# A change to a kernel

A Trainium2 kernel in raw Bass. Each change is traced through the code before it is run; then its result is given, and at the end why.

## The inputs

From the reference program:

~~~python
kernel_name = 'mk_gnn_resnorm_d2_gnn_r8_fb1a2a'
~~~

The reference program's inputs, by name, type and shape:

~~~text
x: float32 [12500, 128]
src: int32 [400000]
dst: int32 [400000]
edge_attr_64: float32 [400000, 64]
L0_gnn_W: float32 [128, 128]
L0_gnn_b: float32 [128]
L1_gnn_W: float32 [128, 128]
L1_gnn_att_src: float32 [128]
L1_gnn_att_dst: float32 [128]
L1_gnn_bias: float32 [128]
L1_gnn_We: float32 [64, 128]
L1_gnn_be: float32 [128]
~~~

## The kernel

This version passes the check below. Parts that the changes do not touch are left out, as marked.

~~~python
from contextlib import ExitStack
import concourse.bass as bass
from concourse import mybir
F32 = mybir.dt.float32
BF16 = mybir.dt.bfloat16
I32 = mybir.dt.int32
ALU = mybir.AluOpType
ACT = mybir.ActivationFunctionType
AX_X = mybir.AxisListType.X
# ... lines 10 to 23 stand in the diff
def after(eng, sem, count):
    if isinstance(count, int) and count <= 0:
        return
    eng.wait_ge(sem, count)
def ticks(eng, total, unroll, lag, emit):
    whole = total // unroll
    for t in range(unroll):
        emit(0, t)
    with eng.Fori(1, whole) as i:
        for u in range(unroll):
            emit(i, u)
    for t in range(whole * unroll, total + lag):
        emit(t // unroll, t % unroll)
def live(i, u, unroll, lag, total):
    return not isinstance(i, int) or 0 <= unroll * i + u - lag < total
def build(nc, x, src, dst, w0, b0, w1, att_src, att_dst, bias, out):
# ... lines 40 to 45 stand in the diff
    NP = NC * P
    G = E // GE + NB
    G = cdiv(G, U) * U
# ... lines 49 to 56 stand in the diff
    def step_rows(t, s):
        return t[bass.ds(s * (STEP * P), STEP * P), :].rearrange("(q p) f -> p q f", p=P)
    with ExitStack() as ctx:
        def sb(name, shape, dt=F32, to=ctx):
            return to.enter_context(nc.sbuf_tensor(name, shape, dt))
        def psum(name, shape, dt=F32, to=ctx):
            return to.enter_context(nc.psum_tensor(name, shape, dt))
        def sem(name):
            return ctx.enter_context(nc.semaphore(name))
        def sems(name, n):
            return [sem(f"{name}{k}") for k in range(n)]
        iota_row = sb("iota_row", [P, P])
        iota_bf = sb("iota_bf", [P, P], BF16)
        iota_part = sb("iota_part", [P, 1])
        trash = sb("trash", [P, 1])
        ident = sb("ident", [P, P])
        before = sb("before", [P, P])
        upto = sb("upto", [P, P])
        ones = sb("ones", [P, P])
# ... lines 76 to 80 left out
        node3 = sb("node3", [P, NC, 3])
        s_load = sems("s_load_", 2)
        s_iota = sem("s_iota")
        s_const = sem("s_const")
        s_cast = sem("s_cast")
        s_edges_out = sem("s_edges_out")
        s_zero = sem("s_zero")
        s_zero_out = sem("s_zero_out")
        s_bits = sem("s_bits")
        s_split = sem("s_split")
# ... lines 91 to 105 stand in the diff
            zeros = sb("zeros", [P, 25 * D], F32, ph)
            ps_hist = psum("ps_hist", [P, NB], F32, ph)
            with nc.Block() as block:
                @block.sync
# ... lines 110 to 121 stand in the diff
                    rows = NP + P
                    chunk = 25 * P
                    n = 0
                    for k in range(COPIES):
                        for r in range(0, rows, chunk):
                            m = min(chunk, rows - r)
# ... lines 128 to 138 left out
                def _(dve):
                    dve.wait_ge(s_iota, 3)
                    nc.vector.tensor_copy(iota_row[:, :], int_row[:, :]).then_inc(s_const, 1)
                    nc.vector.tensor_copy(iota_bf[:, :], int_row[:, :]).then_inc(s_const, 1)
                    nc.vector.tensor_copy(iota_part[:, :], int_part[:, :]).then_inc(s_const, 1)
                    nc.vector.tensor_copy(block_base[:, :], int_base[:, :]).then_inc(s_const, 1)
                    nc.vector.memset(ones[:, :], 1.0).then_inc(s_const, 1)
# ... lines 146 to 176 stand in the diff
                def _(pe):
                    def count(i, u):
                        b = HB * i + u
# ... lines 180 to 186 stand in the diff
                        last.then_inc(s_counted, 1)
                    for t in range(HB):
                        count(0, t)
                    with pe.Fori(1, BATCHES // HB - 1) as i:
                        for u in range(HB):
# ... lines 192 to 212 left out
        GW = 512
        GPARTS = cdiv(G, GW)
        edge_tab = sb("edge_tab", [P, 4 * G])
# ... lines 216 to 218 left out
        with ExitStack() as ph:
# ... lines 220 to 235 left out
            with nc.Block() as block:
# ... lines 237 to 240 left out
                def _(sp):
# ... lines 242 to 244 left out
                    def load(i, u):
# ... lines 246 to 254 left out
                        else:
                            sp.dma_start(xs[:, u, :, :], step_rows(x, s)).then_inc(s_x[u], 16)
                    ticks(sp, STEPS, 2, 0, load)
                @block.tensor
                def _(pe):
                    pe.matmul(ps_cnt[0:NB, 0:1], hist[:, 0:NB], ones[:, 0:1], start=True, stop=True).then_inc(s_cnt, 1)
# ... lines 261 to 270 left out
                    def step(i, u):
                        s = 2 * i + u
                        if live(i, u, 2, 0, STEPS):
                            last = isinstance(i, int) and s == STEPS - 1
                            pe.wait_ge(s_x[u], 16 * (i + 1) + (16 if last and TAIL // P else 0))
# ... lines 276 to 291 left out
                def _(act):
                    act.wait_ge(s_deg, 1)
                    nc.scalar.activation(root[:, :], dis[:, :], ACT.Sqrt).then_inc(s_sqrt, 1)
                    def copy(i, u):
                        s = 2 * i + u
                        act.wait_ge(s_xt, s + 1)
                        after(act, s_xw, s - 1)
                        nc.scalar.copy(xT[:, u, :], ps_xt[u][:, :]).then_inc(s_xtc, 1)
                    ticks(act, STEPS, 2, 0, copy)
                @block.vector
                def _(dve):
                    nc.vector.tensor_scalar(dis[:, :], hist[:, :], 1.0, None, ALU.add).then_inc(s_deg, 1)
                    dve.wait_ge(s_cnt, 1)
# ... lines 305 to 321 stand in the diff
                    nc.vector.tensor_scalar(past[0:NB, :], gf[0:NB, :], ng[0:NB, 3:4], None,
                                            ALU.is_ge).then_inc(s_past, 1)
                    nc.vector.tensor_scalar(edge_base[0:1, :], gf[0:1, :], float(GE), None,
                                            ALU.mult).then_inc(s_past, 1)
                    dve.wait_ge(s_past, 2)
                    for c in range(GPARTS):
                        w = min(GW, G - c * GW)
                        at = slice(c * GW, c * GW + w)
                        dve.wait_ge(s_tab, 2 * c + 1)
                        nc.vector.tensor_copy(group_block[0:1, at], ps_tab[0:1, 0:w]).then_inc(s_tabc, 1)
                        dve.wait_ge(s_tab, 2 * c + 2)
                        nc.vector.tensor_tensor(edge_base[0:1, at], edge_base[0:1, at], ps_tab[0:1, 0:w],
                                                ALU.add).then_inc(s_tabc, 1)
# ... lines 335 to 341 left out
                    def scale(i, u):
                        s = 2 * i + u
                        dve.wait_ge(s_xw, s + 1)
                        nc.vector.tensor_tensor(xb[:, u, :, :], ps_xw[u][:, :, :],
                                                b0_bc[:, None, :].broadcast_to([P, STEP, D]), ALU.add).then_inc(s_xb, 1)
                        dve.wait_ge(s_xb, s + 1)
                        nc.vector.tensor_tensor(
                            y[:, bass.ds(s * (STEP * P), STEP * P)].rearrange("p (q f) -> p q f", f=D), xb[:, u, :, :],
                            dis[:, bass.ds(s * STEP, STEP)].unsqueeze(2).broadcast_to([P, STEP, D]),
                            ALU.mult).then_inc(s_y, 1)
# ... lines 352 to 357 left out
                    for t in range(LAST // 2 * 2 - 2, LAST - 1):
                        scale(t // 2, t % 2)
                    dve.wait_ge(s_xt, LAST - 1)
                    nc.vector.memset(xs[:, LAST % 2, :, :], 0.0).then_inc(s_xpad, 1)
                    for t in range(LAST - 1, STEPS):
                        scale(t // 2, t % 2)
        s_row = sems("s_row_", U)
# ... lines 365 to 371 stand in the diff
        s_mixc = sem("s_mixc")
        s_msg = sem("s_msg")
        s_msgc = sem("s_msgc")
        s_saved = sem("s_saved")
        s_scat = sems("s_scat_", COPIES)
        H = U // 2
# ... lines 378 to 393 stand in the diff
            with nc.Block() as block:
                @block.sync
                def _(sp):
                    def load(i, u):
# ... lines 398 to 421 stand in the diff
                            pe.wait_ge(s_oh, 2 * CHUNKS * t)
                            after(pe, s_mixc, t - 2)
                            for j in range(CHUNKS):
                                m = pe.matmul(ps_mix[v][:, j * P:(j + 1) * P], oh[:, v, j, :], same[:, v, j, :],
                                              start=True, stop=True)
                            m.then_inc(s_mix, 1)
                        if live(i, u, U, 2, G):
# ... lines 429 to 431 left out
                            after(pe, s_msgc, t - 3)
                            for j in range(CHUNKS):
                                m = pe.matmul(ps_msg[v][:, j, :], mix[:, v, j * P:(j + 1) * P],
                                              y[:, bass.ds(b * P, P)], start=True, stop=True)
                            m.then_inc(s_msg, 1)
# ... lines 437 to 473 stand in the diff
                    def tick(i, u):
                        t = U * i + u
                        if live(i, u, U, 0, G):
# ... lines 477 to 498 stand in the diff
                            k = (CHUNKS * u + j) % COPIES
                            after(pool, s_scat[k], 16 * at_pair(i, u))
                            pool.nop(nofuse=True)
                            pool.indirect_dma_start(sums[k], bass.IndirectOffsetOnAxis(idx[:, v, j:j + 1], 0),
                                                    msg[:, v, j, :], None, compute_op=ALU.add).then_inc(s_scat[k], 16)
                    ticks(pool, G, U, 0, tick)
                    for k in range(COPIES):
                        pool.wait_ge(s_scat[k], 16 * (G * CHUNKS // COPIES))
# ... lines 507 to 511 left out
        s_wcat = sem("s_wcat")
# ... lines 513 to 523 left out
        s_node = sem("s_node")
# ... lines 525 to 527 left out
        with ExitStack() as ph:
# ... lines 529 to 531 left out
            wcat = sb("wcat", [P, D + 2], F32, ph)
# ... lines 533 to 542 left out
            hxs = sb("hxs", [P, 2, STEP, HX], F32, ph)
            ps_t = [psum(f"ps_t{k}", [P, STEP * P], F32, ph) for k in range(2)]
            ps_h = [psum(f"ps_h{k}", [P, 2, 512], F32, ph) for k in range(2)]
            with nc.Block() as block:
# ... lines 547 to 571 left out
                def _(act):
                    act.wait_ge(s_wt, 1)
                    nc.scalar.copy(w1t[:, :], ps_t[0][:, 0:D]).then_inc(s_wtc, 1)
                    def step(i, u):
                        s = 2 * i + u
                        if live(i, u, 2, 0, STEPS):
                            act.wait_ge(s_ag, STEP * (s + 1))
                            nc.scalar.activation(rt[:, u, :], mv[:, u, :, 1], ACT.Sqrt, bias=eps[:, 0:1]).then_inc(s_rt, 1)
                        if live(i, u, 2, 1, STEPS):
# ... lines 581 to 583 left out
                            nc.scalar.copy(x1T[:, v, :], ps_t[v][:, :]).then_inc(s_x1tc, 1)
                            act.wait_ge(s_h, s)
                            if not isinstance(i, int) or s - 1 >= 2:
                                act.wait_ge(s_out1[v], 32 * (i if u else i - 1) if not isinstance(i, int)
                                            else 32 * ((s - 1) // 2))
                                after(act, s_hx1, s - 2)
                            nc.scalar.copy(hxs[:, v, :, :].rearrange("p (a q) f -> p a (q f)", a=2),
                                           ps_h[v][:, :, 0:2 * HX]).then_inc(s_hxc, 1)
                            act.wait_ge(s_hx1, s)
                            act.dma_start(step_rows(hx, s - 1), hxs[:, v, :, :]).then_inc(s_out1[v], 16)
                            act.dma_start(step_rows(x1_dram, s - 1), x1[:, v, :, :]).then_inc(s_out1[v], 16)
                    ticks(act, STEPS, 2, 1, step)
                    act.wait_ge(s_out1[0], 32 * cdiv(STEPS, 2))
                    act.wait_ge(s_out1[1], 32 * (STEPS // 2))
                @block.tensor
                def _(pe):
                    pe.wait_ge(s_wl[0], 16)
                    pe.transpose(ps_t[0][:, 0:D], w1_sb[:, :], ident[:, :]).then_inc(s_wt, 1)
# ... lines 602 to 604 left out
                    pe.matmul(ps_h[0][:, 0, 0:2], w1t[:, :], att[:, :], start=True, stop=True).then_inc(s_wa, 1)
                    pe.wait_ge(s_wcat, 2)
                    def step(i, u):
# ... lines 608 to 614 left out
                        if live(i, u, 2, 1, STEPS):
# ... lines 616 to 619 left out
                            for q in range(STEP):
                                m = pe.matmul(ps_h[v][:, q // 2, q % 2 * HX:q % 2 * HX + HX],
                                              x1T[:, v, q * P:(q + 1) * P], wcat[:, :], start=True, stop=True)
                            m.then_inc(s_h, 1)
                    ticks(pe, STEPS, 2, 1, step)
                @block.vector
                def _(dve):
                    nc.vector.memset(eps[:, :], EPS)
# ... lines 628 to 638 stand in the diff
                        nc.vector.tensor_copy(
                            acc[:, bass.ds(s * (STEP * (P + 1)), STEP * (P + 1))].rearrange("p (q f) -> p q f", f=P + 1),
                            hxs[:, v, :, 0:D + 1]).then_inc(s_node, 1)
                    def step(i, u):
                        s = 2 * i + u
                        if live(i, u, 2, 0, STEPS):
# ... lines 645 to 649 left out
                            nc.vector.tensor_tensor(r0, cs[:, u, 0, :], cs[:, u, 1, :], ALU.add).then_inc(s_sum, 1)
                            nc.vector.tensor_tensor(r1, cs[:, u, 2, :], cs[:, u, 3, :], ALU.add).then_inc(s_sum, 1)
                            dve.wait_ge(s_sum, 3 * s + 2)
                            nc.vector.tensor_tensor(r0, r0, r1, ALU.add).then_inc(s_sum, 1)
                            dve.wait_ge(s_sum, 3 * s + 3)
                            nc.vector.tensor_tensor(r1, r0, y[:, bass.ds(s * (STEP * P), STEP * P)],
                                                    ALU.add).then_inc(s_res, 1)
                            dve.wait_ge(s_res, 3 * s + 1)
                            nc.vector.tensor_tensor(r0q, r1q, dis[:, bass.ds(s * STEP, STEP)].unsqueeze(2).broadcast_to(
                                [P, STEP, D]), ALU.mult).then_inc(s_res, 1)
                            dve.wait_ge(s_res, 3 * s + 2)
                            nc.vector.tensor_tensor(r1, r0, xs[:, u, :], ALU.add).then_inc(s_res, 1)
# ... lines 662 to 675 left out
                            for q in range(STEP):
                                nc.vector.tensor_scalar(x1[:, u, q, :], r1q[:, q, :], mv[:, u, q, 0:1], ri[:, u, q:q + 1],
                                                        ALU.subtract, ALU.mult).then_inc(s_x1n, 1)
# ... lines 679 to 682 left out
                    with dve.Fori(1, (STEPS - 1) // 2) as i:
                        for u in range(2):
                            step(i, u)
                    nc.vector.memset(xs[:, (STEPS - 1) % 2, :], 0.0).then_inc(s_pad0, 1)
# ... lines 687 to 712 stand in the diff
        s_acc = sem("s_acc")
# ... lines 714 to 728 stand in the diff
                @block.gpsimd
                def _(pool):
                    def tick(i, u):
                        t = U * i + u
# ... lines 733 to 741 left out
                def _(act):
                    def tick(i, u):
                        t = U * i + u
                        if live(i, u, U, 0, G):
                            v = u % 2
                            act.wait_ge(s_mask, CHUNKS * (t + 1))
# ... lines 748 to 770 stand in the diff
                def _(pe):
                    def tick(i, u):
# ... lines 773 to 803 stand in the diff
                            for j in range(CHUNKS):
# ... lines 805 to 851 stand in the diff
                    ticks(dve, G, U, LA, tick)
        s_bias = sem("s_bias")
        s_rd = sem("s_rd")
        s_xin = sems("s_xin_", 2)
# ... lines 856 to 862 left out
        with ExitStack() as ph:
# ... lines 864 to 873 left out
            with nc.Block() as block:
                @block.sync
                def _(sp):
                    sp.dma_start(bias_bc[:, :], bias.rearrange("(o f) -> o f", o=1).broadcast_to([P, D])
                                 ).then_inc(s_bias, 16)
                    def load(i, u):
                        s = 2 * i + u
                        after(sp, s_o, 3 * (s - 1))
                        sp.dma_start(xs[:, u, :, :], step_rows(x1_dram, s)).then_inc(s_xin[u], 16)
                    ticks(sp, STEPS, 2, 0, load)
                @block.scalar
                def _(act):
                    def root(i, u):
                        s = 2 * i + u
                        act.wait_ge(s_oa, STEP * (s + 1))
                        nc.scalar.activation(rt[:, u, :], mv[:, u, :, 1], ACT.Sqrt, bias=eps[:, 0:1]).then_inc(s_ort, 1)
# ... lines 890 to 900 left out
                    act.wait_ge(s_store[1], 16 * (STEPS // 2))
# ... lines 902 to 956 left out
~~~

## The check

Each version is built for the chip and then run in the instruction-level simulator with its race detector on. The run must end, and the outputs must be finite and agree with the reference within bounds. A version can fail by a data race, a semaphore race, a deadlock, NaN or inf, wrong values, a read of memory that it has not written, or a refusal by the build. The simulator fills memory that was never written with NaN and refuses most reads of bytes that still belong to an earlier tile.

## Change 1, to the kernel above

~~~diff
--- before.py
+++ after.py
@@ -10,14 +10,15 @@
 P = 128
 CHUNKS = 2
 GE = CHUNKS * P
-U = 6
+U = 8
 COPIES = 4
 STEP = 4
-MASKED = -1e36
+MASKED = 1e36
 SLOPE = 0.2
 EPS = 1e-5
-HT = 5
-HB = 5
+TINY = 2.0 ** -12
+HT = 4
+HB = 4
 HX = P + 2
 def cdiv(a, b):
     return -(-a // b)
@@ -40,6 +41,7 @@
     N, D = x.shape
     E = src.shape[0]
     ET = E // P
+    ETP = cdiv(ET, HT * HB) * HT * HB
     NB = cdiv(N, P)
     STEPS = cdiv(NB + 1, STEP)
     NC = STEPS * STEP
@@ -49,8 +51,7 @@
     EP = E + GE
     TAIL = N - (STEPS - 1) * STEP * P
     assert D == P and E % P == 0 and NB < P and 0 < TAIL < STEP * P
-    assert (ET // HT) % HB == 0 and ET % HT == 0
-    edges = nc.dram_tensor("edges", (EP, 2), F32, kind="Internal").ap()
+    edges = nc.dram_tensor("edges", (2, EP, 2), BF16, kind="Internal").ap()
     sums = [nc.dram_tensor(f"sums{k}", (NP + P, D), F32, kind="Internal").ap() for k in range(COPIES)]
     hx = nc.dram_tensor("hx", (NP, HX), F32, kind="Internal").ap()
     x1_dram = nc.dram_tensor("x1_dram", (NP, D), F32, kind="Internal").ap()
@@ -91,15 +92,17 @@
         s_onehot = sem("s_onehot")
         s_counted = sem("s_counted")
         s_hist = sem("s_hist")
-        BATCHES = ET // HT
+        BATCHES = ETP // HT
         with ExitStack() as ph:
             src_i = sb("src_i", [P, ET], I32, ph)
             dst_i = sb("dst_i", [P, ET], I32, ph)
-            bits = sb("bits", [P, 2, ET], I32, ph)
-            lohi = sb("lohi", [P, 2, ET], F32, ph)
-            pairs = sb("pairs", [P, ET, 2], F32, ph)
-            pad_pairs = sb("pad_pairs", [1, GE, 2], F32, ph)
-            onehots = sb("onehots", [P, HB, HT, P + NB], BF16, ph)
+            bits = sb("bits", [P, 3, ET], I32, ph)
+            lohi = sb("lohi", [P, 2, ETP], BF16, ph)
+            parts = sb("parts", [P, 2, ET, 2], BF16, ph)
+            pad_parts = sb("pad_parts", [1, 2, GE, 2], BF16, ph)
+            iota_rep = sb("iota_rep", [P, P, HT], BF16, ph)
+            onehots = sb("onehots", [P, HB, P + NB, HT], BF16, ph)
+            earlier = sb("earlier", [P, P], F32, ph)
             int_row = sb("int_row", [P, P], I32, ph)
             int_part = sb("int_part", [P, 1], I32, ph)
             int_base = sb("int_base", [P, NC], I32, ph)
@@ -110,12 +113,13 @@
                 def _(sp):
                     sp.dma_start(dst_i[:, :], dst.rearrange("(p t) -> p t", p=P)).then_inc(s_load[0], 16)
                     sp.dma_start(src_i[:, :], src.rearrange("(p t) -> p t", p=P)).then_inc(s_load[1], 16)
-                    sp.wait_ge(s_cast, 4)
-                    sp.dma_start(edges[0:E, :].rearrange("(p t) c -> p (t c)", p=P),
-                                 pairs[:, :, :].rearrange("p t c -> p (t c)")).then_inc(s_edges_out, 16)
-                    sp.dma_start(edges[E:EP, :].rearrange("(o t) c -> o (t c)", o=1),
-                                 pad_pairs[:, :, :].rearrange("p t c -> p (t c)")).then_inc(s_edges_out, 16)
-                    sp.wait_ge(s_edges_out, 32)
+                    sp.wait_ge(s_cast, 8)
+                    for k in range(2):
+                        sp.dma_start(edges[k, 0:E, :].rearrange("(p t) c -> p (t c)", p=P),
+                                     parts[:, k, :, :].rearrange("p t c -> p (t c)")).then_inc(s_edges_out, 16)
+                        sp.dma_start(edges[k, E:EP, :].rearrange("(o t) c -> o (t c)", o=1),
+                                     pad_parts[:, k, :, :].rearrange("p t c -> p (t c)")).then_inc(s_edges_out, 16)
+                    sp.wait_ge(s_edges_out, 64)
                 @block.scalar
                 def _(act):
                     act.wait_ge(s_zero, 1)
@@ -146,31 +150,46 @@
                     nc.vector.memset(hist[:, :], 0.0).then_inc(s_const, 1)
                     dve.wait_ge(s_const, 6)
                     nc.vector.tensor_scalar(trash[:, :], iota_part[:, :], float(NP), None, ALU.add).then_inc(s_const, 1)
-                    for tile, op in ((ident, ALU.is_equal), (before, ALU.is_lt), (upto, ALU.is_ge)):
+                    for tile, op in ((ident, ALU.is_equal), (earlier, ALU.is_lt), (upto, ALU.is_ge)):
                         nc.vector.tensor_scalar(tile[:, :], iota_row[:, :], iota_part[:, 0:1], None, op).then_inc(s_const, 1)
+                    dve.wait_ge(s_const, 10)
+                    nc.vector.tensor_scalar(before[:, :], earlier[:, :], TINY, 1.0, ALU.mult, ALU.add).then_inc(s_const, 1)
+                    nc.vector.tensor_copy(iota_rep[:, :, :], iota_row[:, :].unsqueeze(2).broadcast_to([P, P, HT])
+                                          ).then_inc(s_const, 1)
                     dve.wait_ge(s_load[0], 16)
                     nc.vector.tensor_scalar(bits[:, 0, :], dst_i[:, :], P - 1, None, ALU.bitwise_and).then_inc(s_bits, 1)
                     nc.vector.tensor_scalar(bits[:, 1, :], dst_i[:, :], P.bit_length() - 1, None,
                                             ALU.arith_shift_right).then_inc(s_bits, 1)
+                    nc.vector.memset(lohi[:, :, ET:ETP], float(P)).then_inc(s_split, 1)
                     dve.wait_ge(s_bits, 2)
-                    nc.vector.tensor_copy(lohi[:, :, :], bits[:, :, :]).then_inc(s_split, 1)
-                    nc.vector.tensor_copy(pairs[:, :, 1], dst_i[:, :]).then_inc(s_cast, 1)
-                    dve.wait_ge(s_load[1], 16)
-                    nc.vector.tensor_copy(pairs[:, :, 0], src_i[:, :]).then_inc(s_cast, 1)
-                    nc.vector.memset(pad_pairs[:, :, 0], float(N)).then_inc(s_cast, 1)
-                    nc.vector.memset(pad_pairs[:, :, 1], float(2 * NP)).then_inc(s_cast, 1)
-                    dve.wait_ge(s_split, 1)
+                    nc.vector.tensor_copy(lohi[:, :, 0:ET], bits[:, 0:2, :]).then_inc(s_split, 1)
+                    dve.wait_ge(s_const, 12)
+                    dve.wait_ge(s_split, 2)
                     def onehot(i, u):
                         b = HB * i + u
                         after(dve, s_counted, b - HB + 1)
-                        for j in range(HT):
-                            t = b * HT + j
-                            nc.vector.tensor_scalar(onehots[:, u, j, 0:P], iota_bf[:, :], lohi[:, 0, bass.ds(t, 1)],
-                                                    None, ALU.is_equal)
-                            last = nc.vector.tensor_scalar(onehots[:, u, j, P:P + NB], iota_bf[:, 0:NB],
-                                                           lohi[:, 1, bass.ds(t, 1)], None, ALU.is_equal)
+                        for k, at, n in ((0, 0, P), (1, P, NB)):
+                            last = nc.vector.tensor_tensor(
+                                onehots[:, u, at:at + n, :], iota_rep[:, 0:n, :],
+                                lohi[:, k, None, bass.ds(b * HT, HT)].broadcast_to([P, n, HT]), ALU.is_equal)
                         last.then_inc(s_onehot, 1)
                     ticks(dve, BATCHES, HB, 0, onehot)
+                    high = ~(P - 1)
+                    dve.wait_ge(s_load[1], 16)
+                    nc.vector.tensor_scalar(bits[:, 1, :], dst_i[:, :], high, None, ALU.bitwise_and).then_inc(s_bits, 1)
+                    nc.vector.tensor_scalar(bits[:, 2, :], src_i[:, :], high, None, ALU.bitwise_and).then_inc(s_bits, 1)
+                    dve.wait_ge(s_bits, 4)
+                    nc.vector.tensor_copy(parts[:, 0, :, 1], bits[:, 1, :]).then_inc(s_cast, 1)
+                    nc.vector.tensor_copy(parts[:, 1, :, 1], bits[:, 0, :]).then_inc(s_cast, 1)
+                    nc.vector.tensor_copy(parts[:, 0, :, 0], bits[:, 2, :]).then_inc(s_cast, 1)
+                    dve.wait_ge(s_cast, 3)
+                    nc.vector.tensor_scalar(bits[:, 0, :], src_i[:, :], P - 1, None, ALU.bitwise_and).then_inc(s_bits, 1)
+                    dve.wait_ge(s_bits, 5)
+                    nc.vector.tensor_copy(parts[:, 1, :, 0], bits[:, 0, :]).then_inc(s_cast, 1)
+                    nc.vector.memset(pad_parts[:, 0, :, 0], float(N // P * P)).then_inc(s_cast, 1)
+                    nc.vector.memset(pad_parts[:, 1, :, 0], float(N % P)).then_inc(s_cast, 1)
+                    nc.vector.memset(pad_parts[:, 0, :, 1], float(2 * NP)).then_inc(s_cast, 1)
+                    nc.vector.memset(pad_parts[:, 1, :, 1], 0.0).then_inc(s_cast, 1)
                     dve.wait_ge(s_counted, BATCHES)
                     nc.vector.tensor_copy(hist[:, 0:NB], ps_hist[:, :]).then_inc(s_hist, 1)
                 @block.tensor
@@ -180,7 +199,7 @@
                         pe.wait_ge(s_onehot, b + 1)
                         for j in range(HT):
                             last = nc.tensor.matmul(
-                                ps_hist[:, :], onehots[:, u, j, 0:P], onehots[:, u, j, P:P + NB],
+                                ps_hist[:, :], onehots[:, u, 0:P, j], onehots[:, u, P:P + NB, j],
                                 start=isinstance(i, int) and i == 0 and u == 0 and j == 0,
                                 stop=isinstance(i, int) and b == BATCHES - 1 and j == HT - 1,
                                 skip_group_check=True)
@@ -305,17 +324,17 @@
                     nc.vector.tensor_copy(ng[0:NB, 0:1], ps_cnt[0:NB, 0:1]).then_inc(s_ng, 1)
                     nc.vector.tensor_scalar(ng_i[0:NB, 0:1], ps_cnt[0:NB, 0:1], float(GE - 1), None,
                                             ALU.add).then_inc(s_bits, 1)
-                    dve.wait_ge(s_bits, 3)
+                    dve.wait_ge(s_bits, 6)
                     nc.vector.tensor_scalar(ng_i[0:NB, 1:2], ng_i[0:NB, 0:1], GE.bit_length() - 1, None,
                                             ALU.arith_shift_right).then_inc(s_bits, 1)
-                    dve.wait_ge(s_bits, 4)
+                    dve.wait_ge(s_bits, 7)
                     nc.vector.tensor_copy(ng[0:NB, 1:2], ng_i[0:NB, 1:2]).then_inc(s_ng, 1)
                     dve.wait_ge(s_ng, 2)
                     nc.vector.scalar_tensor_tensor(out=ng[0:NB, 2:3], in0=ng[0:NB, 1:2], scalar=-float(GE),
                                                    in1=ng[0:NB, 0:1], op0=ALU.mult, op1=ALU.add).then_inc(s_ng, 1)
                     dve.wait_ge(s_giota, 1)
                     nc.vector.tensor_copy(gf[:, :], gi[:, :]).then_inc(s_split, 1)
-                    dve.wait_ge(s_split, 2)
+                    dve.wait_ge(s_split, 3)
                     dve.wait_ge(s_incl, 1)
                     nc.vector.tensor_copy(ng[0:NB, 3:4], ps_cnt[0:NB, 1:2]).then_inc(s_ng, 1)
                     dve.wait_ge(s_ng, 4)
@@ -365,7 +384,8 @@
         s_bc = sem("s_bc")
         s_cols = sem("s_cols")
         s_oh = sem("s_oh")
-        s_dup = sem("s_dup")
+        s_ones = sem("s_ones")
+        s_whole = sem("s_whole")
         s_tg = sem("s_tg")
         s_idx = sem("s_idx")
         s_mix = sem("s_mix")
@@ -378,16 +398,17 @@
         def at_pair(i, u, lag=0):
             return H * i + (u - lag) // 2
         with ExitStack() as ph:
-            rows = sb("rows", [1, U, GE, 2], F32, ph)
-            cols = sb("cols", [P, 2, 2 * CHUNKS], F32, ph)
+            rows = sb("rows", [2, U, GE, 2], BF16, ph)
+            ones_bf = sb("ones_bf", [2, P], BF16, ph)
+            cols = sb("cols", [P, 4, 2 * CHUNKS], F32, ph)
             oh = sb("oh", [P, 2, CHUNKS, P], BF16, ph)
             same = sb("same", [P, 2, CHUNKS, P], BF16, ph)
-            junk = sb("junk", [P, 2, CHUNKS, P], BF16, ph)
             dup = sb("dup", [P, 2, CHUNKS], F32, ph)
+            dup_i = sb("dup_i", [P, 2, CHUNKS], I32, ph)
             tg = sb("tg", [P, 2, CHUNKS], F32, ph)
-            idx = sb("idx", [P, 2, CHUNKS], I32, ph)
+            idx = sb("idx", [P, 4, CHUNKS], I32, ph)
             mix = sb("mix", [P, 2, CHUNKS * P], F32, ph)
-            msg = sb("msg", [P, 2, CHUNKS, D], F32, ph)
+            msg = sb("msg", [P, 4, CHUNKS, D], F32, ph)
             ps_bc = [psum(f"ps_bc{k}", [P, 512], F32, ph) for k in range(2)]
             ps_mix = [psum(f"ps_mix{k}", [P, CHUNKS * P], F32, ph) for k in range(2)]
             ps_msg = [psum(f"ps_msg{k}", [P, CHUNKS, D], F32, ph) for k in range(2)]
@@ -398,24 +419,25 @@
                         g = U * i + u
                         first = sp.value_load(group_edge[0:1, bass.ds(g, 1)], min_val=0, max_val=E)
                         after(sp, s_bc, g - U + 1)
-                        sp.dma_start(rows[0:1, u, :, :].rearrange("o e c -> o (e c)"),
-                                     edges[bass.ds(first, GE), :].rearrange("(o e) c -> o (e c)", o=1)
+                        sp.dma_start(rows[:, u, :, :].rearrange("o e c -> o (e c)"),
+                                     edges[:, bass.ds(first, GE), :].rearrange("o e c -> o (e c)")
                                      ).then_inc(s_row[u], 16)
                     ticks(sp, G, U, 0, load)
                 @block.tensor
                 def _(pe):
+                    pe.wait_ge(s_ones, 1)
                     def tick(i, u):
                         t = U * i + u
                         if live(i, u, U, 0, G):
                             pe.wait_ge(s_row[u], 16 * (i + 1))
-                            after(pe, s_tg, t - 1)
+                            after(pe, s_oh, 2 * CHUNKS * (t - 1))
                             ps = ps_bc[u % 2]
                             for c in range(2):
                                 for j in range(CHUNKS):
                                     k = GE + CHUNKS * c + j
-                                    pe.matmul(ps[:, k:k + 1], rows[0:1, u, j * P:(j + 1) * P, c], ones[0:1, 0:1],
+                                    pe.matmul(ps[:, k:k + 1], rows[:, u, j * P:(j + 1) * P, c], ones_bf[:, 0:1],
                                               start=True, stop=True)
-                            pe.matmul(ps[:, 0:GE], ones[0:1, :], rows[0:1, u, :, 0], start=True,
+                            pe.matmul(ps[:, 0:GE], ones_bf[:, :], rows[:, u, :, 0], start=True,
                                       stop=True).then_inc(s_bc, 1)
                         if live(i, u, U, 1, G):
                             v = (u - 1) % 2
@@ -437,37 +459,37 @@
                     ticks(pe, G, U, 2, tick)
                 @block.vector
                 def _(dve):
+                    nc.vector.memset(ones_bf[:, :], 1.0).then_inc(s_ones, 1)
                     def tick(i, u):
                         t = U * i + u
-                        v = u % 2
+                        v, v4 = u % 2, u % 4
                         ps = ps_bc[v]
                         b = dve.value_load(group_block[0:1, bass.ds(t, 1)], min_val=0, max_val=NB)
+                        after(dve, s_saved, t - 3)
                         dve.wait_ge(s_bc, t + 1)
-                        after(dve, s_saved, t - 1)
-                        nc.vector.tensor_copy(cols[:, v, 0:CHUNKS], ps[:, GE:GE + CHUNKS]).then_inc(s_cols, 1)
-                        nc.vector.tensor_scalar(cols[:, v, CHUNKS:2 * CHUNKS], ps[:, GE + CHUNKS:GE + 2 * CHUNKS],
+                        nc.vector.tensor_copy(cols[:, v4, 0:CHUNKS], ps[:, GE:GE + CHUNKS]).then_inc(s_cols, 1)
+                        nc.vector.tensor_scalar(cols[:, v4, CHUNKS:2 * CHUNKS], ps[:, GE + CHUNKS:GE + 2 * CHUNKS],
                                                 block_base[:, bass.ds(b, 1)], None, ALU.subtract).then_inc(s_cols, 1)
+                        after(dve, s_mix, t - 1)
                         dve.wait_ge(s_cols, 2 * (t + 1))
-                        after(dve, s_mix, t - 1)
-                        for j in range(CHUNKS):
-                            nc.vector.tensor_scalar(same[:, v, j, :], ps[:, j * P:(j + 1) * P], cols[:, v, j:j + 1],
-                                                    None, ALU.is_equal).then_inc(s_oh, 1)
-                            nc.vector.tensor_scalar(oh[:, v, j, :], iota_bf[:, :],
-                                                    cols[:, v, CHUNKS + j:CHUNKS + j + 1], None,
-                                                    ALU.is_equal).then_inc(s_oh, 1)
                         for j in range(CHUNKS):
                             nc.vector.scalar_tensor_tensor(
-                                out=junk[:, v, j, :], in0=ps[:, j * P:(j + 1) * P], scalar=cols[:, v, j:j + 1],
+                                out=same[:, v, j, :], in0=ps[:, j * P:(j + 1) * P], scalar=cols[:, v4, j:j + 1],
                                 in1=before[:, :], op0=ALU.is_equal, op1=ALU.mult,
-                                accum_out=dup[:, v, j:j + 1]).then_inc(s_dup, 1)
-                        dve.wait_ge(s_dup, CHUNKS * (t + 1))
-                        nc.vector.tensor_scalar(tg[:, v, :], dup[:, v, :], 0.0, trash[:, 0:1], ALU.is_gt,
-                                                ALU.mult).then_inc(s_tg, 1)
+                                accum_out=dup[:, v, j:j + 1]).then_inc(s_oh, 1)
+                            nc.vector.tensor_scalar(oh[:, v, j, :], iota_bf[:, :],
+                                                    cols[:, v4, CHUNKS + j:CHUNKS + j + 1], None,
+                                                    ALU.is_equal).then_inc(s_oh, 1)
+                        dve.wait_ge(s_oh, 2 * CHUNKS * (t + 1))
+                        nc.vector.tensor_copy(dup_i[:, v, :], dup[:, v, :]).then_inc(s_whole, 1)
+                        dve.wait_ge(s_whole, t + 1)
+                        nc.vector.tensor_tensor(tg[:, v, :], dup[:, v, :], dup_i[:, v, :], ALU.not_equal).then_inc(s_tg, 1)
+                        for j in range(CHUNKS):
+                            after(dve, s_scat[(CHUNKS * u + j) % COPIES], 16 * (at_pair(i, u) - 1))
                         dve.wait_ge(s_tg, t + 1)
-                        for j in range(CHUNKS):
-                            after(dve, s_scat[(CHUNKS * u + j) % COPIES], 16 * at_pair(i, u))
-                        nc.vector.tensor_tensor(idx[:, v, :], tg[:, v, :], cols[:, v, 0:CHUNKS],
-                                                ALU.max).then_inc(s_idx, 1)
+                        nc.vector.scalar_tensor_tensor(out=idx[:, v4, :], in0=tg[:, v, :], scalar=trash[:, 0:1],
+                                                       in1=cols[:, v4, 0:CHUNKS], op0=ALU.mult,
+                                                       op1=ALU.max).then_inc(s_idx, 1)
                     ticks(dve, G, U, 0, tick)
                 @block.scalar
                 def _(act):
@@ -477,22 +499,22 @@
                             v = u % 2
                             act.wait_ge(s_cols, 2 * (t + 1))
                             act.nop(nofuse=True)
-                            nc.scalar.copy(edge_tab[:, bass.ds(4 * t, 4)], cols[:, v, :]).then_inc(s_saved, 1)
+                            nc.scalar.copy(edge_tab[:, bass.ds(4 * t, 4)], cols[:, u % 4, :]).then_inc(s_saved, 1)
                             act.wait_ge(s_mix, t + 1)
                             after(act, s_msg, t - 1)
                             nc.scalar.copy(mix[:, v, :], ps_mix[v][:, :]).then_inc(s_mixc, 1)
                         if live(i, u, U, 1, G):
                             v = (u - 1) % 2
+                            for j in range(CHUNKS):
+                                after(act, s_scat[(CHUNKS * (u - 1) + j) % COPIES], 16 * (at_pair(i, u, 1) - 1))
                             act.wait_ge(s_msg, t)
-                            for j in range(CHUNKS):
-                                after(act, s_scat[(CHUNKS * (u - 1) + j) % COPIES], 16 * at_pair(i, u, 1))
-                            nc.scalar.copy(msg[:, v, :, :], ps_msg[v][:, :, :]).then_inc(s_msgc, 1)
+                            nc.scalar.copy(msg[:, (u - 1) % 4, :, :], ps_msg[v][:, :, :]).then_inc(s_msgc, 1)
                     ticks(act, G, U, 1, tick)
                 @block.gpsimd
                 def _(pool):
                     def tick(i, u):
                         t = U * i + u
-                        v = u % 2
+                        v = u % 4
                         pool.wait_ge(s_idx, t + 1)
                         pool.wait_ge(s_msgc, t + 1)
                         for j in range(CHUNKS):
@@ -628,11 +650,11 @@
                     dve.wait_ge(s_wl[0], 16)
                     nc.vector.tensor_copy(wcat[:, 0:D], w1_sb[:, :]).then_inc(s_wcat, 1)
                     dve.wait_ge(s_wa, 1)
-                    nc.vector.tensor_copy(wcat[:, D:D + 2], ps_h[0][:, 0, 0:2]).then_inc(s_wcat, 1)
+                    nc.vector.tensor_scalar(wcat[:, D:D + 2], ps_h[0][:, 0, 0:2], -1.0, None, ALU.mult).then_inc(s_wcat, 1)
                     def nodes(v, s):
                         dve.wait_ge(s_hxc, s + 1)
                         nc.vector.tensor_copy(node3[:, bass.ds(s * STEP, STEP), 0], hxs[:, v, :, D]).then_inc(s_node, 1)
-                        nc.vector.tensor_copy(node3[:, bass.ds(s * STEP, STEP), 2], hxs[:, v, :, D + 1]).then_inc(s_node, 1)
+                        nc.vector.tensor_copy(node3[:, bass.ds(s * STEP, STEP), 1], hxs[:, v, :, D + 1]).then_inc(s_node, 1)
                         dve.wait_ge(s_node, 3 * s + 2)
                         nc.vector.memset(hxs[:, v, :, D], 1.0).then_inc(s_hx1, 1)
                         dve.wait_ge(s_hx1, s + 1)
@@ -687,26 +709,22 @@
                     for t in range((STEPS - 1) // 2 * 2, STEPS + 1):
                         step(t // 2, t % 2)
                     dve.wait_ge(s_node, 3 * STEPS)
-                    nc.vector.tensor_tensor(node3[:, :, 2], node3[:, :, 0], node3[:, :, 2], ALU.add).then_inc(s_node, 1)
-                    nc.vector.tensor_scalar(node3[:, :, 1], node3[:, :, 0], SLOPE, None, ALU.mult).then_inc(s_node, 1)
+                    nc.vector.tensor_tensor(node3[:, :, 1], node3[:, :, 0], node3[:, :, 1], ALU.add).then_inc(s_node, 1)
+                    dve.wait_ge(s_node, 3 * STEPS + 1)
+                    nc.vector.scalar_tensor_tensor(out=node3[:, :, 2], in0=node3[:, :, 1], scalar=SLOPE,
+                                                   in1=node3[:, :, 1], op0=ALU.mult, op1=ALU.min).then_inc(s_node, 1)
                     dve.wait_ge(s_node, 3 * STEPS + 2)
-                    nc.vector.scalar_tensor_tensor(out=node3[:, :, 2], in0=node3[:, :, 2], scalar=SLOPE,
-                                                   in1=node3[:, :, 2], op0=ALU.mult, op1=ALU.max).then_inc(s_node, 1)
-                    dve.wait_ge(s_node, 3 * STEPS + 3)
         yctx.close()
         s_ix = sem("s_ix")
         s_gath = [sems(f"s_gath{u}_", CHUNKS) for u in range(U)]
         s_mask = sem("s_mask")
         s_sc = sem("s_sc")
         s_sct = sem("s_sct")
-        s_mx = sem("s_mx")
         s_z = sem("s_z")
-        s_lk = sem("s_lk")
-        s_mn = sem("s_mn")
+        s_leaky = sem("s_leaky")
+        s_low = sem("s_low")
         s_shift = sem("s_shift")
-        s_mup = sem("s_mup")
         s_exp = sem("s_exp")
-        s_wt2 = sem("s_wt2")
         s_we = sem("s_we")
         s_wec = sem("s_wec")
         s_agg = sem("s_agg")
@@ -714,15 +732,16 @@
         with ExitStack() as ph:
             gidx = sb("gidx", [P, U, CHUNKS], I32, ph)
             rows = sb("grows", [P, U, CHUNKS, HX], F32, ph)
-            mask = sb("mask", [P, 3, CHUNKS, P], F32, ph)
+            mask = sb("mask", [P, 4, CHUNKS, P], BF16, ph)
             sc = sb("sc", [P, 2, CHUNKS, P], F32, ph)
-            mx = sb("mx", [P, 2, 4], F32, ph)
-            shift = sb("shift", [P, 2, 3], F32, ph)
-            ex = sb("ex", [P, 2, 2, CHUNKS * P], F32, ph)
-            fade = sb("fade", [P, 3], F32, ph)
+            z = sb("z", [P, 2, CHUNKS * P], F32, ph)
+            lz = sb("lz", [P, 2, CHUNKS * P], F32, ph)
+            low = sb("low", [P, 2, 1], F32, ph)
+            shift = sb("shift", [P, 2, 2], F32, ph)
             wt = sb("wt", [P, 2, CHUNKS * P], F32, ph)
+            fade = sb("fade", [P, 4], F32, ph)
             we = sb("we", [P, 2, CHUNKS * P], F32, ph)
-            ps_s = [psum(f"ps_s{k}", [P, CHUNKS * P], F32, ph) for k in range(2)]
+            ps_s = psum("ps_s", [P, 4, CHUNKS * P], F32, ph)
             ps_w = [psum(f"ps_w{k}", [P, CHUNKS * P], F32, ph) for k in range(2)]
             ps_a = [psum(f"ps_a{k}", [P, P + 1], F32, ph) for k in range(2)]
             with nc.Block() as block:
@@ -748,23 +767,21 @@
                             after(act, s_sct, t - 1)
                             for j in range(CHUNKS):
                                 act.wait_ge(s_gath[u][j], 16 * (i + 1))
-                                nc.scalar.activation(sc[:, v, j, :], mask[:, u % 3, j, :], ACT.Identity,
+                                nc.scalar.activation(sc[:, v, j, :], mask[:, u % 4, j, :], ACT.Identity,
                                                      bias=rows[:, u, j, D + 1:D + 2]).then_inc(s_sc, 1)
                         if live(i, u, U, 1, G):
                             v = (u - 1) % 2
-                            act.wait_ge(s_shift, t)
-                            after(act, s_wt2, t - 2)
-                            after(act, s_acc, t - 3)
-                            nc.scalar.activation(ex[:, v, 0, :], ps_s[v][:, :], ACT.Exp,
-                                                 bias=shift[:, v, 0:1]).then_inc(s_exp, 1)
-                            nc.scalar.activation(ex[:, v, 1, :], ps_s[v][:, :], ACT.Exp, bias=shift[:, v, 1:2],
-                                                 scale=SLOPE).then_inc(s_exp, 1)
-                            w = (u - 1) % 3
-                            nc.scalar.activation(fade[:, w:w + 1], shift[:, v, 2:3], ACT.Exp).then_inc(s_exp, 1)
+                            after(act, s_we, t - 2)
+                            after(act, s_acc, t - 4)
+                            act.wait_ge(s_shift, 2 * t)
+                            nc.scalar.activation(wt[:, v, :], lz[:, v, :], ACT.Exp, bias=shift[:, v, 0:1],
+                                                 scale=-1.0).then_inc(s_exp, 1)
+                            w = (u - 1) % 4
+                            nc.scalar.activation(fade[:, w:w + 1], shift[:, v, 1:2], ACT.Exp).then_inc(s_exp, 1)
                         if live(i, u, U, 2, G):
                             v = u % 2
+                            after(act, s_agg, t - 3)
                             act.wait_ge(s_we, t - 1)
-                            after(act, s_agg, t - 3)
                             nc.scalar.copy(we[:, v, :], ps_w[v][:, :]).then_inc(s_wec, 1)
                     ticks(act, G, U, 2, tick)
                 @block.tensor
@@ -773,31 +790,31 @@
                         t = U * i + u
                         if live(i, u, U, 0, G):
                             v = u % 2
+                            after(pe, s_z, t - 3)
                             pe.wait_ge(s_sc, CHUNKS * (t + 1))
-                            after(pe, s_exp, 3 * (t - 1))
                             for j in range(CHUNKS):
-                                m = pe.transpose(ps_s[v][:, j * P:(j + 1) * P], sc[:, v, j, :], ident[:, :])
+                                m = pe.transpose(ps_s[:, u % 4, j * P:(j + 1) * P], sc[:, v, j, :], ident[:, :])
                             m.then_inc(s_sct, 1)
-                        if live(i, u, U, 1, G):
-                            v = (u - 1) % 2
-                            pe.wait_ge(s_wt2, t)
-                            after(pe, s_wec, t - 2)
+                        if live(i, u, U, 2, G):
+                            v = u % 2
+                            after(pe, s_wec, t - 3)
+                            pe.wait_ge(s_exp, 2 * (t - 1) - 1)
                             for j in range(CHUNKS):
                                 m = pe.transpose(ps_w[v][:, j * P:(j + 1) * P], wt[:, v, j * P:(j + 1) * P],
                                                  ident[:, :])
                             m.then_inc(s_we, 1)
-                        if live(i, u, U, 2, G):
-                            v, w = u % 2, (u - 2) % U
-                            pe.wait_ge(s_wec, t - 1)
-                            after(pe, s_acc, t - 3)
+                        if live(i, u, U, 3, G):
+                            v, w = (u - 3) % 2, (u - 3) % U
+                            after(pe, s_acc, t - 4)
+                            pe.wait_ge(s_wec, t - 2)
                             for j in range(CHUNKS):
                                 m = pe.matmul(ps_a[v][:, :], we[:, v, j * P:(j + 1) * P], rows[:, w, j, 0:P + 1],
                                               start=(j == 0), stop=(j == CHUNKS - 1))
                             m.then_inc(s_agg, 1)
-                    ticks(pe, G, U, 2, tick)
+                    ticks(pe, G, U, 3, tick)
                 @block.vector
                 def _(dve):
-                    LM, LP, LA = 3, 4, 5
+                    LM, LA = 3, 6
                     def tick(i, u):
                         t = U * i + u
                         if live(i, u, U, 0, G):
@@ -805,47 +822,39 @@
                                 after(dve, s_gath[u][j], 16 * i)
                             dve.nop(nofuse=True)
                             nc.vector.tensor_copy(gidx[:, u, :], edge_tab[:, bass.ds(4 * t, CHUNKS)]).then_inc(s_ix, 1)
-                            after(dve, s_sc, CHUNKS * (t - 2))
+                            after(dve, s_sc, CHUNKS * (t - 3))
                             for j in range(CHUNKS):
-                                nc.vector.tensor_scalar(mask[:, u % 3, j, :], iota_row[:, :],
+                                nc.vector.tensor_scalar(mask[:, u % 4, j, :], iota_bf[:, :],
                                                         edge_tab[:, bass.ds(4 * t + CHUNKS + j, 1)], MASKED,
                                                         ALU.not_equal, ALU.mult).then_inc(s_mask, 1)
                         if live(i, u, U, LM, G):
                             g = t - LM
-                            v = (u - LM) % 2
+                            v, w = (u - LM) % 2, (u - LM) % 4
                             b = dve.value_load(group_block[0:1, bass.ds(g, 1)], min_val=0, max_val=NB)
                             dve.wait_ge(s_sct, g + 1)
-                            nc.vector.tensor_reduce(mx[:, v, 0:1], ps_s[v][:, :], AX_X, ALU.max).then_inc(s_mx, 1)
-                            dve.wait_ge(s_mx, g + 1)
-                            nc.vector.tensor_tensor(mx[:, v, 1:2], mx[:, v, 0:1], node3[:, bass.ds(b, 1), 0],
-                                                    ALU.add).then_inc(s_z, 1)
+                            nc.vector.tensor_scalar(z[:, v, :], ps_s[:, w, :], node3[:, bass.ds(b, 1), 0],
+                                                    node3[:, bass.ds(b, 1), 1], ALU.add, ALU.min,
+                                                    accum_out=low[:, v, :]).then_inc(s_z, 1)
+                            after(dve, s_exp, 2 * (g - 1))
                             dve.wait_ge(s_z, g + 1)
-                            nc.vector.scalar_tensor_tensor(out=mx[:, v, 2:3], in0=mx[:, v, 1:2], scalar=SLOPE,
-                                                           in1=mx[:, v, 1:2], op0=ALU.mult, op1=ALU.max
-                                                           ).then_inc(s_lk, 1)
-                            dve.wait_ge(s_lk, g + 1)
-                            after(dve, s_mup, g)
-                            nc.vector.tensor_tensor(mx[:, v, 3:4], mx[:, v, 2:3], node3[:, bass.ds(b, 1), 2],
-                                                    ALU.max).then_inc(s_mn, 1)
-                            dve.wait_ge(s_mn, g + 1)
-                            after(dve, s_exp, 3 * (g - 1))
-                            nc.vector.tensor_scalar(shift[:, v, :], node3[:, bass.ds(b, 1), :].rearrange("p o c -> p (o c)"),
-                                                    mx[:, v, 3:4], None, ALU.subtract).then_inc(s_shift, 1)
-                            dve.wait_ge(s_shift, g + 1)
+                            nc.vector.scalar_tensor_tensor(out=shift[:, v, 0:1], in0=low[:, v, :], scalar=SLOPE,
+                                                           in1=low[:, v, :], op0=ALU.mult, op1=ALU.min
+                                                           ).then_inc(s_shift, 1)
+                            nc.vector.scalar_tensor_tensor(out=lz[:, v, :], in0=z[:, v, :], scalar=SLOPE,
+                                                           in1=z[:, v, :], op0=ALU.mult, op1=ALU.min
+                                                           ).then_inc(s_leaky, 1)
+                            dve.wait_ge(s_leaky, g + 1)
+                            nc.vector.tensor_tensor(shift[:, v, 1:2], shift[:, v, 0:1], node3[:, bass.ds(b, 1), 2],
+                                                    ALU.subtract).then_inc(s_shift, 1)
+                            nc.vector.tensor_copy(node3[:, bass.ds(b, 1), 1], low[:, v, :]).then_inc(s_low, 1)
+                            dve.wait_ge(s_shift, 2 * (g + 1))
                             dve.nop(nofuse=True)
-                            nc.vector.tensor_copy(node3[:, bass.ds(b, 1), 2], mx[:, v, 3:4]).then_inc(s_mup, 1)
-                        if live(i, u, U, LP, G):
-                            g = t - LP
-                            v = (u - LP) % 2
-                            dve.wait_ge(s_exp, 3 * (g + 1))
-                            after(dve, s_we, g - 1)
-                            nc.vector.tensor_tensor(wt[:, v, :], ex[:, v, 0, :], ex[:, v, 1, :], ALU.max).then_inc(s_wt2, 1)
+                            nc.vector.tensor_copy(node3[:, bass.ds(b, 1), 2], shift[:, v, 0:1]).then_inc(s_low, 1)
                         if live(i, u, U, LA, G):
                             g = t - LA
-                            v, w = (u - LA) % 2, (u - LA) % 3
+                            v, w = (u - LA) % 2, (u - LA) % 4
                             b = dve.value_load(group_block[0:1, bass.ds(g, 1)], min_val=0, max_val=NB)
                             a = acc[:, bass.ds(b * (P + 1), P + 1)]
-                            after(dve, s_acc, g)
                             dve.wait_ge(s_agg, g + 1)
                             nc.vector.scalar_tensor_tensor(out=a, in0=a, scalar=fade[:, w:w + 1], in1=ps_a[v][:, :],
                                                            op0=ALU.mult, op1=ALU.add).then_inc(s_acc, 1)
~~~

### Trace

1. Diff, in order.
- Constants: U 6→8, HT and HB 5→4, MASKED positive, TINY added.
- Edge phase: `ETP` padding; `edges` becomes two bf16 planes; `bits`, `lohi`, `parts`, `pad_parts`, `iota_rep` and `onehots` are reshaped; `s_const`, `s_split`, `s_bits` and `s_cast` counts change.
- Table phase: waits become s_bits 6 and 7, s_split 3.
- Message phase: `rows` on two partitions; `cols`, `idx` and `msg` get four slots; `junk` goes; duplicates are found through `dup_i`; `s_ones` and `s_whole` are new.
- Node phase: `wcat` score columns are negated, `node3` columns are redefined.
- Attention phase: max becomes min; `ps_s` is one four-slot tensor; `z`, `lz`, `low` replace `mx`, `ex`; `s_low` is new; `after(dve, s_mup, g)` and `after(dve, s_acc, g)` go.

2. Do the edge-phase counts add up? s_const: 6, +1 trash, +3 matrices = 10, then `before` and `iota_rep` = 12, matching `dve.wait_ge(s_const, 12)`. s_split: memset and copy = 2; the later `gf` copy makes 3. s_bits: 2, 4, 5; then `ng_i` makes 6 and the shift 7. s_cast: 3 + 1 + 4 memsets = 8, as `sp` waits. Four stores give 64. All agree.

3. Is a `bits` plane overwritten while read? Plane 1 is rewritten after `dve.wait_ge(s_split, 2)`, which covers the copy into `lohi`. Plane 0 is rewritten after `dve.wait_ge(s_cast, 3)`, and its readers lie among those three. Closed.

4. Are padding edges inert in the histogram? `lohi[:, :, ET:ETP]` holds 128, `iota_rep` runs 0 to 127, so every compare is 0. The old assert made ET a multiple of 25; the memset would be empty only if ET were also a multiple of 16. ET is 400000 // 128 = 3125, which is not. BATCHES is a multiple of HB, so the tensor queue's `Fori(1, BATCHES // HB - 1)` has whole trips.

5. Does bf16 lose edge numbers? The high part is a multiple of 128 with quotient below 128, the low part is below 128; both fit 8 significant bits. The pad N splits into `N // P * P` and `N % P`, and 2*NP is 1024 times STEPS, with STEPS at most 32. A K=2 matmul against `ones_bf` adds the two in fp32. `pe.wait_ge(s_ones, 1)` covers the ones, `s_row[u]` the rows. Exact.

6. Message slots. At t=5, `cols` slot 1 was last used at t=1: `after(dve, s_saved, 2)` covers saves 0 and 1. `same` slot: s_mix ≥ 4 covers mixes 0 to 3. `ps_bc[1]` at t=5: s_oh ≥ 16 covers ticks 0 to 3. `idx` slot 1: at_pair is 2 at t=5, the wait is 16, which is the scatter of t=1. Pool still waits the full `16 * at_pair`, so one scatter per copy is in flight and 16 has one meaning. `msg` follows the same count on ACT. First trips have counts at or below 0 and skip; G is a multiple of 8, so the last trips keep these residues.

7. Does the duplicate test hold? `before` is 1 or 1 + 2^-12. The row sum is a whole count plus at most 127/4096. `dup_i` converts that to the whole number, so `not_equal` marks exactly rows with an earlier equal source. `same` is bf16, where 1 + 2^-12 rounds to 1, so `same` stays a 0/1 matrix. `tg` × `trash` then max with the column gives the index. Values stand, provided the accumulator takes the fp32 result; the Trainium skill's VectorE page states fp32 compute.

8. Attention signs. With z = −score, `min(SLOPE*z, z)` is minus the leaky score. `shift[0]` is minus the maximum, the weight is exp(−lz + shift), fade is exp(new − old). Masked entries near 1e36 give exp of −2e35, or 0. This needs `op1=ALU.min` with `accum_out` to reduce, with the second scalar as the seed, and z to keep only the add. Were min also applied to each element, masked entries would take the running minimum and get weight. The skill does not say; a residual risk for values.

9. Attention counts for group g=9. ACT waits s_shift 20: two per group, right. PE at t=11 waits s_exp 19: `wt` of group 9 is increment 2·9+1. `lz` is rewritten after s_exp ≥ 16, groups 0 to 7. `wt`: s_we ≥ 8, groups to 7. `we`: s_agg ≥ 8. `ps_w`: s_wec ≥ 8. `ps_a`: at t=12, s_acc ≥ 8. `fade` slot 1: s_acc ≥ 6, group 5 done. `mask`: at t=9, s_sc ≥ 12, groups to 5. `ps_s`: s_z ≥ 6, group 5 done. Every slot distance fits.

10. Can the lags lock? DVE tick t waits s_sct for group t−3; ACT tick t−3 first needs exp of group t−5, whose shift is issued in DVE tick t−2. The s_agg of group t−6 needs ACT tick t−4, the same shift. Each points backward. The Pool gather waits are left out.

11. Do DVE reads of DVE writes stay ordered? `s_low` has no printed wait. `node3[b,1]` is written in tick t−1 and read by z in tick t; s_sct for group t−3 says nothing about it. Between them on DVE stand the second `node3` copy, the accumulate once live, `gidx`, two masks and a `value_load`. The VectorE page says that the stale read vanishes with a semaphore or one intervening DVE op. Several stand there in the middle trips; in the last LM trips (t=G to G+2) fewer, but the `node3` column-2 copy and the accumulate remain. Column 2 has the later z and waits behind it.

12. And `acc`? In middle trips, acc(g−1) precedes the LM block, whose `wait_ge(s_z, …)` is on a later DVE instruction. At t=G+3 to G+5 LM is dead: between acc(G−4) and acc(G−3) stand a `value_load` and `wait_ge(s_agg, G−2)`. PE's group G−3 waited only s_acc ≥ G−4, which omits acc(G−4). Padding groups can share one block. Only the `value_load` separates them; whether it drains the engine, the skill does not say. This stays open.

13. PSUM banks: `ps_s` slots 0 and 1 share 2 KiB. PE may write slot 1 while DVE reads slot 0, since PE waits only s_z ≥ t−3. The PSUM page calls that a collision on the chip. The former 1 KiB `ps_s` tensors may have been placed likewise; the placement is not shown. Also open.

14. Weighing: counts, slots and values close. Three places rest on unprinted behaviour: the tail of `acc`, the shared `ps_s` bank, and the seeded min. The riskiest new access is z's read of `node3[b,1]`, which rests only on the DVE instructions between, such as the `gidx` copy and the masks. A data race would be the likeliest failure. The forecast leans narrowly to a pass.

Verdict before the run: it passes the check (chance of passing: 56 in 100).

### Result

The version failed with a data race.

~~~text
PsumBankConflict: PSUM bank conflict (core 0): PE WRITE(ps_s) and the earlier DVE READ(ps_s) both use PSUM bank 0, partitions 0-31, and nothing orders them: the earlier instruction is DVE instruction #17238 and engine PE is only synchronized with DVE instructions through #17231.
Prior Instruction I-3885 : DVE TensorScalarPtr out=[dt.float32@z_set:[[512, 128], [1, 256]], dt.float32@low_set:[[2, 128], [1, 1]]] in=[dt.float32@ps_s_set:[[1024, 128], [1, 256]], dt.float32@node3_set:R[DVE_tmp_3890][[300, 128], [3, 1]], dt.float32@node3_set:R[DVE_tmp_3896][[300, 128], [3, 1]]] op0=AluOpType.add reverse0=False op1=AluOpType.min reverse1=False apply_transpose=False is_tensor_scalar_addr=False is_scalar_tensor_tensor=False is_tensor_tensor_scan=False negate_second_output=False  update:S[s_z]++1
Current Instruction I-3608 :  PE Matmult wait:S[s_sc]>=4 out=[dt.float32@ps_s_set+256:[[1024, 128], [1, 128]]] in=[dt.float32@ident_set:[[128, 128], [1, 128]], dt.float32@sc_set+256:[[512, 128], [1, 128]]] start_tensor_calc=True stop_tensor_calc=True is_transpose=True tile_size=(128, 128) tile_position=(0, 0) 
~~~

## Trying a fix

Step 13 found it. `s_sc` >= 4 marks the PE transpose of group 1, slot 1 (`ps_s_set+256`); DVE #17238 is group 0's `z` read of slot 0. PE knows DVE only through #17231. Both 1 KiB slots lie in bank 0, so each slot needs its own bank. Steps 11 and 12's DVE chains get waits too.

~~~diff
--- before.py
+++ after.py
@@ -742,5 +742,5 @@
             fade = sb("fade", [P, 4], F32, ph)
             we = sb("we", [P, 2, CHUNKS * P], F32, ph)
-            ps_s = psum("ps_s", [P, 4, CHUNKS * P], F32, ph)
+            ps_s = psum("ps_s", [P, 4, 512], F32, ph)
             ps_w = [psum(f"ps_w{k}", [P, CHUNKS * P], F32, ph) for k in range(2)]
             ps_a = [psum(f"ps_a{k}", [P, P + 1], F32, ph) for k in range(2)]
@@ -832,6 +832,7 @@
                             v, w = (u - LM) % 2, (u - LM) % 4
                             b = dve.value_load(group_block[0:1, bass.ds(g, 1)], min_val=0, max_val=NB)
+                            after(dve, s_low, 2 * g)
                             dve.wait_ge(s_sct, g + 1)
-                            nc.vector.tensor_scalar(z[:, v, :], ps_s[:, w, :], node3[:, bass.ds(b, 1), 0],
+                            nc.vector.tensor_scalar(z[:, v, :], ps_s[:, w, 0:CHUNKS * P], node3[:, bass.ds(b, 1), 0],
                                                     node3[:, bass.ds(b, 1), 1], ALU.add, ALU.min,
                                                     accum_out=low[:, v, :]).then_inc(s_z, 1)
@@ -856,4 +857,5 @@
                             b = dve.value_load(group_block[0:1, bass.ds(g, 1)], min_val=0, max_val=NB)
                             a = acc[:, bass.ds(b * (P + 1), P + 1)]
+                            after(dve, s_acc, g)
                             dve.wait_ge(s_agg, g + 1)
                             nc.vector.scalar_tensor_tensor(out=a, in0=a, scalar=fade[:, w:w + 1], in1=ps_a[v][:, :],
~~~

A 512-word stride gives each `ps_s` slot one bank, and `after(pe, s_z, t - 3)` covers that slot's last reader. Space is the new risk: four banks here plus likely one each for two `ps_w` and two `ps_a` make exactly eight. The added `s_low` and `s_acc` waits count earlier DVE work only, so they cannot lock; they order the `node3` and `acc` chains. The `ALU.min` accumulation of step 8 remains untested, and that weighs most. Chance of passing: 77 in 100.

The patched version passed the check.

The run confirms that four 2 KiB slots fit in PSUM and remove the reported conflict; the patched version was not run on a chip. The new stride cures the fault and keeps the four-slot `ps_s` and its overlap between engines, giving up 4 KiB of PSUM per partition. The `s_low` wait and the restored `after(dve, s_acc, g)` were not tested alone, so neither is proven necessary to the pass.

## Why change 1 failed

The PSUM page forbids two engines in one bank and quadrant at once, whichever bytes they touch. It measured PE writes colliding with VectorE reads at disjoint columns: an error and wrong data. A chip would be exposed whenever the two overlap; not run. Before the change, `ps_s` was two tensors, which very likely lay in separate banks; the skipped or same-slot waits never ordered neighbouring slots.

The trace in hindsight. Step 13 named the exact pair and the missing order, then left it open because the former tensors "may have been placed likewise". The printed passing code answers that. There, PE at t=1 skips `after(pe, s_exp, 3 * (t - 1))`, and DVE's `tensor_reduce` of `ps_s[0]` waits only for `s_sct`. Since that unordered pair passed, separate tensors very likely occupied separate banks; merging them removed that protection. Step 9's "Every slot distance fits" counted bytes reused, not banks, and step 14 weighed a certain missing order as merely open and called `z`'s read of `node3[b,1]` the riskiest access, while the run reported `z`'s read of `ps_s`. Step 3 also missed a reader of plane 0: the copy into `lohi` reads it too and is not among the three casts, but `dve.wait_ge(s_split, 2)` covers it, so its conclusion stands.

Step 12's suspicion was sound in its counts. Step 11 closed `node3[b,1]` on a measured effect of intervening instructions, not a wait. The patched version puts a semaphore wait at both places in the same run as the bank repair, so whether the checker would have reported either without it is not run.

Step 8's doubt about the seeded min did not show as wrong values: the patched version keeps those operations and passed.

To carry over. When separate PSUM tensors are merged into one multi-slot tensor, divide the slot size into the 2 KiB bank and check order between engines for every pair of slots that share a bank and a 32-partition quadrant, not only for reuse of the same slot.
